# A change to a kernel

A Trainium2 kernel in raw Bass. Each change is traced through the code before it is run; then its result is given, and at the end why.

## The inputs

From the reference program:

~~~python
kernel_name = 'mk_flamingo_gated_d4_seqx_r4_73cd3e'
~~~

The reference program's inputs, by name, type and shape:

~~~text
x: float32 [16, 128, 256]
ctx_1024: float32 [16, 128, 256]
mask_BxSxS2_ik1: int32 [16, 128, 128]
g_xattn: float32 [4]
g_ffn: float32 [4]
L0_ffn_norm1_w: float32 [256]
L0_ffn_Wq: float32 [256, 256]
L0_ffn_Wk: float32 [256, 64]
L0_ffn_Wv: float32 [256, 64]
L0_ffn_Wo: float32 [256, 256]
L0_ffn_norm2_w: float32 [256]
L0_ffn_router_w: float32 [256, 8]
L0_ffn_router_b: float32 [8]
L0_ffn_W1: float32 [8, 256, 1024]
L0_ffn_b1: float32 [8, 1024]
L0_ffn_W2: float32 [8, 256, 1024]
L0_ffn_b2: float32 [8, 1024]
L0_ffn_W3: float32 [8, 1024, 256]
L0_ffn_b3: float32 [8, 256]
L1_xattn_Wq: float32 [256, 256]
L1_xattn_bq: float32 [256]
L1_xattn_Wk: float32 [256, 256]
L1_xattn_bk: float32 [256]
L1_xattn_Wv: float32 [256, 256]
L1_xattn_bv: float32 [256]
L1_xattn_Wo: float32 [256, 256]
L1_xattn_bo: float32 [256]
L1_ffn_sg_w: float32 [512, 256]
L1_ffn_su_w: float32 [512, 256]
L1_ffn_sd_w: float32 [256, 512]
L1_ffn_router_w: float32 [8, 256]
L1_ffn_routing_bias: float32 [8]
L1_ffn_wg: float32 [8, 512, 256]
L1_ffn_wu: float32 [8, 512, 256]
L1_ffn_wd: float32 [8, 256, 512]
L2_xattn_w_sim: float32 [768]
L2_xattn_b_sim: float32 [1]
L2_xattn_W_qv: float32 [1024, 256]
L2_xattn_b_qv: float32 [256]
L2_ffn_clip_x: float32 [1]
L2_ffn_clip_down: float32 [1]
L2_ffn_w_gate: float32 [704, 256]
L2_ffn_w_up: float32 [704, 256]
L2_ffn_w_down: float32 [256, 704]
L3_xattn_gamma: float32 [256]
L3_xattn_beta: float32 [256]
L3_ffn_Wg: float32 [4, 256]
L3_ffn_bg: float32 [4]
L3_ffn_Wi: float32 [1024, 256]
L3_ffn_Wo: float32 [256, 1024]
L3_ffn_A: float32 [4, 4, 256]
L3_ffn_B: float32 [4, 1024, 4]
~~~

## The kernel

This version passes the check below. Parts that the changes do not touch are left out, as marked.

~~~python
from contextlib import ExitStack
import numpy as np
import concourse.bass as bass
from concourse import mybir
ALU = mybir.AluOpType
ACT = mybir.ActivationFunctionType
AX = mybir.AxisListType.X
F32 = mybir.dt.float32
BF16 = mybir.dt.bfloat16
F32R = mybir.dt.float32r
I32 = mybir.dt.int32
U32 = mybir.dt.uint32
B, S, D = 16, 128, 256
P = 128
# ... lines 15 to 23 left out
BANK = 512
# ... lines 25 to 60 left out
def build(nc, I, out):
# ... lines 62 to 64 left out
    def sb_in(ctx, name, shape, dt=F32):
        return ctx.enter_context(nc.sbuf_tensor(name, shape, dt))
# ... lines 67 to 76 left out
    with top:
# ... lines 78 to 86 left out
        PS = top.enter_context(nc.psum_tensor("PS", [P, NB, BANK], F32))
# ... lines 88 to 130 left out
        def pair_bank(i, dt):
            v = PS[:, i, :]
            if dt == BF16:
                v = v.bitcast(BF16)[:, 0:BANK]
# ... lines 135 to 267 left out
        def project(tag, W, sources, jobs_of, ones=None, loads=(), combine=None, on_pool=None):
            BLOCKS = T // BANK
# ... lines 270 to 274 left out
            with nc.Block() as block:
# ... lines 276 to 282 left out
                def _(pe):
                    if loads:
                        pe.wait_ge(s_ld, 16 * len(loads))
                    for j, (n, (src, at, cols, r, eng, _)) in enumerate(jobs):
                        if j >= NB:
                            pe.wait_ge(s_dve if jobs[j - NB][1][4] == "dve" else s_act, emptied(j - NB))
                        for k in range(KD):
                            if r is None:
                                ins = nc.tensor.matmul(PS[:, j % NB, :], W[:, k, at:at + cols],
                                                       sources[src][:, k, n * BANK:(n + 1) * BANK],
                                                       start=(k == 0), stop=(k == KD - 1))
                            else:
                                tok = n * BANK + r * S
# ... lines 296 to 330 left out
        def cols_job(src, at, dst, c, n, bias=None):
            def empty(bank):
                target = dst[:, c, n * BANK:(n + 1) * BANK]
# ... lines 334 to 337 left out
        def values_job(src, at, V, heads, n, r, bias=None):
            def empty(bank):
                target = V[:, n * (BANK // S) + r, :, 0:DH]
# ... lines 341 to 345 left out
        def decay_layer():
            with ExitStack() as c:
                SQ = sb_in(c, "l0x_SQ", [P, B, D])
                R = sb_in(c, "l0x_R", [P, B, D])
# ... lines 350 to 386 left out
        def attention_core(tag, QT, KT, V, AO, groups, causal):
            with ExitStack() as c:
                ER, PR, KR = 4, 2, 3
                KBD = sb_in(c, f"{tag}_KBD", [P, KR, 4, P])
                E = sb_in(c, f"{tag}_E", [P, ER, 2 * BANK])
                PT = sb_in(c, f"{tag}_PT", [P, PR, 2 * BANK])
# ... lines 393 to 395 left out
                OS = sb_in(c, f"{tag}_OS", [P, BANK])
# ... lines 397 to 533 left out
        def l0_attention():
            with ExitStack() as c:
                new_zt(c)
                AO = sb_in(c, "l0a_AO", [P, B, D])
                with ExitStack() as c2:
# ... lines 539 to 541 left out
                    with ExitStack() as c3:
# ... lines 543 to 645 left out
                        project("l0a_qkv", W[:, :, :], [ZT], lambda n: (
                            [cols_job(0, 0, QT, k, n) for k in range(KD)]
                            + [cols_job(0, D, KT, k, n) for k in range(KD)]
                            + [values_job(0, 2 * D, V, NG, n, r) for r in range(BANK // S)]), ones=V[:, :, :, DH],
# ... lines 650 to 713 left out
        class KeysValues:
# ... lines 715 to 717 left out
            def __init__(self, tag, lo, hi):
                self.lo, self.hi = lo, hi
                self.s_full, self.s_out = sem(f"{tag}_full"), sem(f"{tag}_out")
            def bank(self, u):
                return PS[:, 4 + u % 4, :]
            def pe(self, pe, lo, hi):
                for u in range(lo, hi):
                    what, n = self.UNITS[u]
                    if u - self.lo >= 4:
                        pe.wait_ge(self.s_out, u - self.lo - 3)
                    for k in range(KD):
                        if what == "k":
                            block, c = n // KD, n % KD
                            ins = nc.tensor.matmul(self.bank(u), l1["WKV"][:, k, c * P:(c + 1) * P],
                                                   CTXT[:, k, block * BANK:(block + 1) * BANK],
# ... lines 733 to 737 left out
            def act(self, act, lo, hi):
                for u in range(lo, hi):
                    what, n = self.UNITS[u]
                    act.wait_ge(self.s_full, u - self.lo + 1)
                    if what == "k":
                        block, c = n // KD, n % KD
                        ins = nc.scalar.activation(l1["KT"][:, c, block * BANK:(block + 1) * BANK], self.bank(u),
# ... lines 745 to 748 left out
                    ins.then_inc(self.s_out, 1)
            def end(self, eng):
                eng.wait_ge(self.s_out, self.hi - self.lo)
        def l1_queries(QT, WO, BO):
            GR, GB = 4, 4
            with ExitStack() as c:
# ... lines 755 to 764 left out
                with nc.Block() as block:
# ... lines 766 to 815 left out
                    def _(act):
# ... lines 817 to 829 left out
                        def queries(g):
                            for k in range(KD):
                                act.wait_ge(s_q, KD * g + k + 1)
                                nc.scalar.activation(QT[:, k, g * BANK:(g + 1) * BANK], qb(k), ACT.Identity,
# ... lines 834 to 843 left out
                    def _(pe):
                        kv.pe(pe, kv.lo, kv.hi)
                        kv.end(pe)
                        for g in range(GR):
# ... lines 848 to 859 left out
                            for k in range(KD):
                                if g >= 1:
                                    pe.wait_ge(s_qt, KD * (g - 1) + k + 1)
                                for j in range(KD):
                                    ins = nc.tensor.matmul(qb(k), WQ[:, j, k * P:(k + 1) * P],
                                                           ZT[:, j, g * BANK:(g + 1) * BANK],
# ... lines 866 to 1211 left out
        class ExpertWeights:
            def __init__(self, c, tag, FF, WUP, WDOWN, TE, bias):
                self.FF, self.WUP, self.WDOWN, self.TE, self.bias = FF, WUP, WDOWN, TE, bias
                self.U = sb_in(c, f"{tag}_U", [P, 2, KD, 2, FF])
                self.DN = sb_in(c, f"{tag}_DN", [P, 2, FF // P, D])
                if bias:
                    self.BU = sb_in(c, f"{tag}_BU", [P, 2, 2, FF // P])
                    self.BROW = sb_in(c, f"{tag}_BROW", [P, 2 * P], F32R)
                    self.PICK = sb_in(c, f"{tag}_PICK", [P, NARROW, FF // P], F32R)
# ... lines 1221 to 1244 left out
        def expert_tiles(tag, weights, TAB, fill=None, place=None):
            FF, bias, U, DN = weights.FF, weights.bias, weights.U, weights.DN
            s_up, s_down = weights.s_up, weights.s_down
            NF = FF // P
            RING = 4
            assert NF % RING == 0
# ... lines 1251 to 1254 left out
            R = lambda t: 2 if big(t) else 1
# ... lines 1256 to 1258 left out
            units = [(t, f) for t in range(tiles) for f in (range(NF) if big(t) else range(0, NF, 2))]
# ... lines 1260 to 1266 left out
            for u, (t, f) in enumerate(units):
                if not big(t):
                    turn_at.setdefault(divmod(NF * t + f + 2, NF), []).append(u)
                split_at.setdefault(divmod(NF * t + f + (1 if big(t) else 3), NF), []).append(u)
            with ExitStack() as c:
# ... lines 1272 to 1281 left out
                SG = place[:, at[0]:at[1]].rearrange("p (f s) -> p f s", f=RING)
                HR = place[:, at[1]:at[2]].rearrange("p (f s) -> p f s", f=RING)
                Y = place[:, at[2]:at[3]].rearrange("p (j r d) -> p j r d", j=2, r=2)
                HH = sb_in(c, f"{tag}_HH", [P, 2, NF, SLOTS], F32R)
                HL = sb_in(c, f"{tag}_HL", [P, 2, NF, SLOTS], F32R)
# ... lines 1287 to 1291 left out
                (s_uh, s_ul, s_dh, s_dl, s_turn, s_ch, s_cl, s_up_done, s_silu, s_hr, s_ht, s_hh, s_hl, s_y,
# ... lines 1293 to 1298 left out
                yb = lambda t: PS[:, 6 + t % 2, 0:R(t) * D].rearrange("p (r d) -> p r d", d=D)
                cols_v = lambda t: tb(t)[:, 0:KD * R(t) * P].rearrange("p (k s) -> p k s", k=KD)
                count = lambda t, f: NF * t + f
                turned = lambda u: sum(1 for q in range(u + 1) if not big(units[q][0]))
                with nc.Block(no_gpsimd_drain=True) as block:
                    @block.sync
                    def _(sp):
# ... lines 1306 to 1311 left out
                        for t in range(tiles):
                            if t >= 2:
# ... lines 1314 to 1316 left out
                                if bias and big(t):
                                    sp.wait_ge(s_hr, first_unit(t - 1))
# ... lines 1319 to 1327 left out
                    def _(pe):
# ... lines 1329 to 1337 left out
                        def up(t, f):
# ... lines 1339 to 1344 left out
                            if u >= 4 and units[u][1] == f:
                                if big(units[u - 4][0]):
                                    pe.wait_ge(s_hr, u - 3)
                                else:
                                    pe.wait_ge(s_hl, u - 3)
# ... lines 1350 to 1369 left out
                        def turn_hidden(u):
                            pe.wait_ge(s_hr, u + 1)
                            for h in range(2):
                                ins = nc.tensor.transpose(pair(hb(u))[:, h, 0:P], HR[:, u % 4, h * P:(h + 1) * P], IDENT)
                            ins.then_inc(s_ht, 1)
                        def down(t, f):
# ... lines 1376 to 1379 left out
                            pe.wait_ge(s_hl, at_unit[t, f] + 1)
                            if f == 0 and t >= 2:
                                pe.wait_ge(s_ycopy, t - 1)
                            for r in range(R(t)):
                                for p, (h, w) in enumerate(((HH, DH), (HH, DL), (HL, DH))):
                                    ins = nc.tensor.matmul(yb(t)[:, r, :], h[:, t % 2, f, r * P:(r + 1) * P],
                                                           w[:, f % RING, :],
                                                           start=(f == 0 and r == 0 and p == 0),
                                                           stop=(f == NF - 1 and r == R(t) - 1 and p == 2),
                                                           skip_group_check=True)
                            ins.then_inc(s_y, 1)
# ... lines 1391 to 1394 left out
                        for t in range(tiles + 1):
                            for f in range(NF):
# ... lines 1397 to 1402 left out
                                if f == NF // 2 and t + 1 < tiles:
                                    turn(t + 1)
                    @block.scalar
                    def _(act):
                        def up_high(n):
                            t, f = divmod(n, NF)
# ... lines 1409 to 1415 left out
                        def down_high(n):
                            t, f = divmod(n, NF)
                            if 0 <= t < tiles:
                                if f == 0:
                                    act.wait_ge(s_down[t % 2], 16 * (t // 2 + 1))
                                if n >= RING:
                                    act.wait_ge(s_y, n - RING + 1)
                                nc.scalar.copy(DH[:, f % RING, :], DN[:, t % 2, f, :]).then_inc(s_dh, 1)
                        def silu(u):
                            t, f = units[u]
                            if u >= 4:
                                act.wait_ge(s_hr, u - 3)
                            if big(t):
                                act.wait_ge(s_up_done, count(t, f) + 1)
                                kw = dict(bias=BU[:, t % 2, 0, f:f + 1]) if bias else {}
                                ins = nc.scalar.activation(SG[:, u % 4, :], hb(u)[:, 0:SLOTS], ACT.Silu, **kw)
                            else:
                                act.wait_ge(s_up_done, count(t, f) + 2)
                                ins = nc.scalar.activation(pair(SG[:, u % 4, :]), pair(hb(u))[:, :, 0:P], ACT.Silu)
                            ins.then_inc(s_silu, 1)
                        def hidden_high(u):
                            t, f = units[u]
                            if t >= 2:
                                act.wait_ge(s_y, count(t - 2, f) + (1 if big(t) else 2))
                            if big(t):
                                act.wait_ge(s_hr, u + 1)
                                ins = nc.scalar.copy(HH[:, t % 2, f, :], HR[:, u % 4, :])
# ... lines 1443 to 1449 left out
                        def out_rows(t):
                            act.wait_ge(s_y, count(t + 1, 0))
                            if t >= 2:
                                act.wait_ge(s_store[t % 2], rows_upto(t - 2))
                            nc.scalar.copy(Y[:, t % 2, 0:R(t), :], yb(t)).then_inc(s_ycopy, 1)
# ... lines 1455 to 1459 left out
                        for t in range(tiles + 1):
                            for f in range(NF):
# ... lines 1462 to 1469 left out
                                if f == NF // 2 and t + 1 < tiles:
# ... lines 1471 to 1474 left out
                    def _(dve):
                        def up_low(n):
                            t, f = divmod(n, NF)
# ... lines 1478 to 1485 left out
                        def hidden(u):
                            t, f = units[u]
                            dve.wait_ge(s_silu, u + 1)
                            if u >= 4:
                                dve.wait_ge(s_hl, u - 3)
                            if not big(t):
                                ins = nc.vector.tensor_tensor(pair(HR[:, u % 4, :]), pair(hb(u))[:, :, P:2 * P],
                                                              pair(SG[:, u % 4, :]), ALU.mult)
                            elif bias:
                                ins = nc.vector.scalar_tensor_tensor(
                                    out=HR[:, u % 4, :], in0=hb(u)[:, SLOTS:2 * SLOTS], scalar=BU[:, t % 2, 1, f:f + 1],
                                    in1=SG[:, u % 4, :], op0=ALU.add, op1=ALU.mult)
                            else:
                                ins = nc.vector.tensor_tensor(HR[:, u % 4, :], hb(u)[:, SLOTS:2 * SLOTS],
                                                              SG[:, u % 4, :], ALU.mult)
                            ins.then_inc(s_hr, 1)
                        def hidden_low(u):
                            t, f = units[u]
                            dve.wait_ge(s_hh, u + 1)
                            if big(t):
                                ins = nc.vector.tensor_tensor(HL[:, t % 2, f, :], HR[:, u % 4, :],
# ... lines 1507 to 1510 left out
                            ins.then_inc(s_hl, 1)
# ... lines 1512 to 1515 left out
                        def out_rows(t):
                            dve.wait_ge(s_y, count(t + 1, 0))
# ... lines 1518 to 1520 left out
                            nc.vector.tensor_tensor(
                                Y[:, t % 2, 0:R(t), :], yb(t),
# ... lines 1523 to 1527 left out
                        for t in range(tiles + 1):
                            for f in range(NF):
# ... lines 1530 to 1536 left out
                                if f == NF // 2 and t + 1 < tiles:
# ... lines 1538 to 1541 left out
                    def _(pool):
# ... lines 1543 to 1559 left out
                        PUT = max(3, NF // 2)
                        for t in range(3):
                            gather(t)
                        for t in range(tiles):
                            for f in range(NF):
# ... lines 1565 to 1574 left out
        class Combine:
            RING = 8
# ... lines 1577 to 1623 left out
                    s_w, s_st, s_sd, s_n, s_tr, s_zt, s_one, s_kv, s_braw, s_brow = (
                        sem(f"l0m_{n}") for n in ("w", "steps", "sd", "normed", "turned", "zt", "ones", "kv_loaded",
                                                  "bias_loaded", "bias_parts"))
                    with nc.Block() as block:
                        @block.sync
                        def _(sp):
                            sp.dma_start(N2[:, :], I["norm2_rows"]).then_inc(s_w, 16)
                            sp.dma_start(RB[:, :], I["l0_rb_rows"]).then_inc(s_w, 16)
                            sp.dma_start(RW[:, :, :],
                                         I["L0_ffn_router_w"].rearrange("(k p) n -> p k n", p=P)).then_inc(s_w, 16)
                            for i, w in enumerate("kv"):
                                sp.dma_start(l1["WKV"][:, :, i * D:(i + 1) * D],
                                             I[f"l1_w{w}_t"].rearrange("(k p) n -> p k n", p=P)).then_inc(s_kv, 16)
                            sp.dma_start(l1["BC"][:, :, :], I["l1_bias_cols"]).then_inc(s_kv, 16)
                            sp.dma_start(BRAW[:, :], I["l0_b12_by_chunk"]).then_inc(s_braw, 16)
                            sp.wait_ge(s_w, 48)
                            sp.wait_ge(s_kv, 48)
                        @block.gpsimd
                        def _(pool):
                            nc.gpsimd.memset(l1["V"][:, :, :, DH], 1.0).then_inc(s_one, 1)
                            pool.wait_ge(s_braw, 16)
                            nc.gpsimd.tensor_copy(weights.BROW[:, :], BRAW[:, :]).then_inc(s_brow, 1)
                            pool.wait_ge(s_brow, 1)
                            nc.gpsimd.tensor_tensor(weights.BROW[64:P, :], BRAW[64:P, :],
                                                    weights.BROW[64:P, :].bitcast(F32), ALU.subtract).then_inc(s_brow, 1)
                            pool.wait_ge(s_brow, 2)
                        @block.scalar
                        def _(act):
                            act.wait_ge(s_st, 1)
                            nc.scalar.activation(SMALL[:, 2, :], SMALL[:, 1, :], ACT.Sqrt).then_inc(s_sd, 1)
                            for i in range(B // 2):
                                act.wait_ge(s_tr, i + 1)
                                nc.scalar.copy(pair_target(ZT, i), pair_bank(i, F32)).then_inc(s_zt, 1)
                        @block.tensor
                        def _(pe):
                            for i in range(B // 2):
                                pe.wait_ge(s_n, 2 * i + 2)
                                turn_pair(i, XN, IDENT).then_inc(s_tr, 1)
                        @block.vector
                        def _(dve):
                            nc.vector.tensor_scalar(SMALL[:, 1, :], SMALL[:, 0, :], 1.0 / D, RMS_EPS,
                                                    ALU.mult, ALU.add).then_inc(s_st, 1)
                            dve.wait_ge(s_sd, 1)
                            nc.vector.reciprocal(SMALL[:, 3, :], SMALL[:, 2, :]).then_inc(s_st, 1)
                            dve.wait_ge(s_st, 2)
                            dve.wait_ge(s_w, 48)
                            for b in range(B):
                                nc.vector.scalar_tensor_tensor(out=XN[:, b, :], in0=Z[:, b, :],
                                                               scalar=SMALL[:, 3, b:b + 1], in1=N2[:, :],
                                                               op0=ALU.mult, op1=ALU.mult).then_inc(s_n, 1)
                    route("l0m_r", RW, RB[:, :], "softmax", 4, W12, XN, TAB, TE, weights, kv)
                expert_tiles("l0m_e", weights, TAB, kv, Z.rearrange("p b d -> p (b d)"))
        def l1_moe():
            l2_tiles()
            with ExitStack() as c:
                W12 = sb_in(c, "l1m_W12", [P, 2, B])
                TAB = SlotTables(c, "l1m")
                TE = sb_in(c, "l1m_TE", [P, ROUTED], I32)
                new_zt(c)
                shared = SharedExpert(c, "l1m_sh", 512, 5)
                with ExitStack() as c1:
                    weights = ExpertWeights(c1, "l1m_e", 512, I["l1_up"], I["l1_down"], TE, None)
                    with ExitStack() as c2:
                        RW = sb_in(c2, "l1m_RW", [P, KD, 8])
                        RB = sb_in(c2, "l1m_RB", [P, 8])
                        SU = sb_in(c2, "l1m_SU", [P, KD, 2, 512])
                        SD = sb_in(c2, "l1m_SD", [P, 4, D])
                        layernorm("l1m_ln", have_stats=True, turned=True, loads=[
                            (RB[:, :], I["l1_rb_rows"]),
                            (RW[:, :, :], I["l1_rw_t"].rearrange("(k p) n -> p k n", p=P)),
                            (SU[:, :, :, :], I["l1_shared_up"]), (SD[:, :, :], I["l1_shared_down"])])
                        route("l1m_r", RW, RB[:, :], "sigmoid", 5, W12, Z, TAB, TE, weights)
                        shared.run("l1m_sh1", 0, B // 2, split=(SU, SD))
                    expert_tiles("l1m_e", weights, TAB)
                combine = Combine(c, "l1m_c", W12)
                shared.run("l1m_sh2", B // 2, B, on_sp=combine.load, combine=combine)
        class SharedExpert:
            def __init__(self, c, tag, FF, gate):
                self.FF, self.gate = FF, gate
                self.UH, self.UL = (sb_in(c, f"{tag}_U{n}", [P, KD, 2, FF], F32R) for n in "HL")
# ... lines 1704 to 1717 stand in the diff
                        sem(f"{tag}_{n}") for n in ("weights_high", "weights_low", "cols_high", "cols_low",
                                                    "up_done", "silu", "hidden", "hidden_high", "hidden_low",
                                                    "down_done", "out"))
                    units = [(n, f) for n in range(BLOCKS) for f in range(NF)]
                    cols = lambda n: ZT[:, :, lo * S + n * TOK:lo * S + (n + 1) * TOK]
                    hb = lambda u, a: PS[:, 2 * (u % 3) + a, 0:TOK]
                    yb = lambda b: PS[:, 6 + b % 2, 0:D]
                    with nc.Block() as block:
                        @block.sync
                        def _(sp):
                            if on_sp is not None:
                                on_sp(sp)
                        @block.tensor
                        def _(pe):
                            def down(n):
                                for r in range(R):
                                    b = n * R + r
                                    if r == 0:
                                        pe.wait_ge(s_hh, NF * (n + 1))
                                        pe.wait_ge(s_hl, NF * (n + 1))
                                        if split:
                                            pe.wait_ge(s_wh, KD + 1)
                                            pe.wait_ge(s_wl, KD + 1)
                                    if b >= 2:
                                        pe.wait_ge(s_out, b - 1)
                                    passes = [(h, w, f) for f in range(NF) for h, w in ((HH, DH), (HH, DL), (HL, DH))]
                                    for p, (h, w, f) in enumerate(passes):
                                        ins = nc.tensor.matmul(yb(b), h[:, n % 2, f, r * P:(r + 1) * P], w[:, f, :],
                                                               start=(p == 0), stop=(p == len(passes) - 1))
                                    ins.then_inc(s_y, 1)
                            for u, (n, f) in enumerate(units):
                                if f == 0:
                                    pe.wait_ge(s_ch, n + 1)
                                    pe.wait_ge(s_cl, n + 1)
                                if u == 0 and split:
                                    pe.wait_ge(s_wh, KD)
                                    pe.wait_ge(s_wl, KD)
                                if u >= 3:
                                    pe.wait_ge(s_hr, u - 2)
                                for a in range(2):
                                    passes = [(w, x, k) for k in range(KD) for w, x in ((UH, CH), (UH, CL), (UL, CH))]
                                    for p, (w, x, k) in enumerate(passes):
                                        ins = nc.tensor.matmul(hb(u, a), w[:, k, a, f * P:(f + 1) * P], x[:, n % 2, k, :],
                                                               start=(p == 0), stop=(p == len(passes) - 1))
                                ins.then_inc(s_up, 1)
                                if f == 1 and n >= 1:
                                    down(n - 1)
                            down(BLOCKS - 1)
                        @block.scalar
                        def _(act):
                            def cols_high(n):
                                if n >= 2:
                                    act.wait_ge(s_up, NF * (n - 1))
                                nc.scalar.copy(CH[:, n % 2, :, :], cols(n)).then_inc(s_ch, 1)
                            def hidden_high(u):
                                n, f = units[u]
                                act.wait_ge(s_hr, u + 1)
                                if n >= 2 and f == 0:
                                    act.wait_ge(s_y, R * (n - 1))
                                nc.scalar.copy(HH[:, n % 2, f, :], HR[:, u % 2, :]).then_inc(s_hh, 1)
                            cols_high(0)
                            if split:
                                for k in range(KD):
                                    nc.scalar.copy(UH[:, k, :, :], split[0][:, k, :, :]).then_inc(s_wh, 1)
                                nc.scalar.copy(DH[:, :, :], split[1][:, :, :]).then_inc(s_wh, 1)
# ... lines 1783 to 1789 stand in the diff
                                if f == 0 and n + 1 < BLOCKS:
                                    cols_high(n + 1)
                            hidden_high(len(units) - 1)
                        @block.vector
                        def _(dve):
                            def cols_low(n):
                                dve.wait_ge(s_ch, n + 1)
                                nc.vector.tensor_tensor(CL[:, n % 2, :, :], cols(n), CH[:, n % 2, :, :].bitcast(F32),
                                                        ALU.subtract).then_inc(s_cl, 1)
                            def hidden_low(u):
                                n, f = units[u]
                                dve.wait_ge(s_hh, u + 1)
                                nc.vector.tensor_tensor(HL[:, n % 2, f, :], HR[:, u % 2, :],
                                                        HH[:, n % 2, f, :].bitcast(F32), ALU.subtract).then_inc(s_hl, 1)
                            def out(b):
                                dve.wait_ge(s_y, b + 1)
                                nc.vector.scalar_tensor_tensor(out=X[:, lo + b, :], in0=yb(b),
                                                               scalar=GATES[:, self.gate:self.gate + 1],
                                                               in1=X[:, lo + b, :], op0=ALU.mult,
                                                               op1=ALU.add).then_inc(s_out, 1)
                            cols_low(0)
                            if split:
                                for k in range(KD):
                                    dve.wait_ge(s_wh, k + 1)
                                    nc.vector.tensor_tensor(UL[:, k, :, :], split[0][:, k, :, :],
                                                            UH[:, k, :, :].bitcast(F32), ALU.subtract).then_inc(s_wl, 1)
                                dve.wait_ge(s_wh, KD + 1)
                                nc.vector.tensor_tensor(DL[:, :, :], split[1][:, :, :], DH[:, :, :].bitcast(F32),
                                                        ALU.subtract).then_inc(s_wl, 1)
                            done, combined = 0, 0
                            for u, (n, f) in enumerate(units):
                                dve.wait_ge(s_silu, u + 1)
                                if u >= 2:
                                    dve.wait_ge(s_hl, u - 1)
                                nc.vector.tensor_tensor(HR[:, u % 2, :], hb(u, 1), SG[:, u % 2, :],
                                                        ALU.mult).then_inc(s_hr, 1)
                                if u >= 1:
                                    hidden_low(u - 1)
                                if f == 0 and n + 1 < BLOCKS:
                                    cols_low(n + 1)
                                if f == 2 and n >= 1:
                                    for r in range(R):
                                        out((n - 1) * R + r)
                                    done = n * R
                                if combine is not None and combined < lo + done:
                                    if combined >= lo:
                                        dve.wait_ge(s_out, combined - lo + 1)
                                    combine.sequence(dve, combined)
                                    combined += 1
                            hidden_low(len(units) - 1)
                            for r in range(R):
                                out((BLOCKS - 1) * R + r)
                            if combine is not None:
                                dve.wait_ge(s_out, BLOCKS * R)
                                for b in range(combined, B):
                                    combine.sequence(dve, b)
                                combine.end(dve)
        def rows_softmax(tag, QT, extra_col, E, NMAX, mask=None, scale=1.0):
            with ExitStack() as c:
                RS = sb_in(c, f"{tag}_RS", [P, 2, B])
                LG = sb_in(c, f"{tag}_LG", [P, 4, S]) if mask else None
                s_s, s_max, s_exp, s_u, s_rec, s_e, s_m = (
                    sem(f"{tag}_{n}") for n in ("scores", "max", "exp", "extra", "recip", "softmax", "masked"))
                W = S + (1 if extra_col else 0)
                with nc.Block() as block:
                    @block.tensor
                    def _(pe):
                        for b in range(B):
                            if b >= 4:
                                pe.wait_ge(s_exp, b - 3)
                            tok = slice(b * S, (b + 1) * S)
                            for k in range(KD):
                                ins = nc.tensor.matmul(PS[:, b % 4, 0:S], QT[:, k, tok], CTXT[:, k, tok],
                                                       start=(k == 0), stop=(k == KD - 1), skip_group_check=True)
                            if extra_col:
                                for k in range(KD):
                                    ins = nc.tensor.matmul(PS[:, b % 4, S:S + 1], ZT[:, k, tok], extra_col[0][:, k, :],
                                                           start=(k == 0), stop=(k == KD - 1), skip_group_check=True)
                            ins.then_inc(s_s, 1)
                    @block.vector
                    def _(dve):
                        for b in range(B):
                            dve.wait_ge(s_s, b + 1)
                            logits = PS[:, b % 4, 0:S]
                            if extra_col:
                                nc.vector.tensor_copy(extra_col[1][:, b:b + 1], PS[:, b % 4, S:S + 1]).then_inc(s_u, 1)
                            if mask:
                                if b >= 4:
                                    dve.wait_ge(s_exp, b - 3)
                                nc.vector.scalar_tensor_tensor(out=LG[:, b % 4, :], in0=logits, scalar=scale,
                                                               in1=mask[0][:, b, :], op0=ALU.mult,
                                                               op1=ALU.mult).then_inc(s_m, 1)
                                dve.wait_ge(s_m, 2 * b + 1)
                                logits = LG[:, b % 4, :]
                                nc.vector.tensor_tensor(logits, logits, mask[1][:, b, :], ALU.add).then_inc(s_m, 1)
                                dve.wait_ge(s_m, 2 * b + 2)
                            nc.vector.tensor_reduce(NMAX[:, b:b + 1], logits, AX, ALU.max,
                                                    negate=True).then_inc(s_max, 1)
                        dve.wait_ge(s_exp, B)
# ... lines 1889 to 1948 left out
        def l2_attention():
# ... lines 1950 to 1953 left out
            with ExitStack() as c:
# ... lines 1955 to 1989 left out
                with nc.Block() as block:
# ... lines 1991 to 2253 left out
                    def _(dve):
# ... lines 2255 to 2301 left out
                        WR, WD, WS, CL, PM, SX = (f2[n] for n in ("WR", "WD", "WS", "CL", "PM", "SX"))
# ... lines 2303 to 2426 left out
        def l2_ffn():
            CL, SX, FS, SD, UPT, DNT = (f2[n] for n in ("CL", "SX", "FS", "SD", "UPT", "DNT"))
            NBLK, BT = T // BANK, BANK // P
            with ExitStack() as c:
# ... lines 2431 to 2435 left out
                SG = f2["WD"][:, :, 0:BANK]
# ... lines 2437 to 2444 left out
                (s_rn, s_zr, s_zc, s_zw, s_zt, s_ze, s_g, s_s, s_h, s_m, s_0, s_hl, s_ha, s_hs, s_hr, s_hc, s_hwd, s_hwa, s_o,
# ... lines 2446 to 2449 left out
                cols = lambda n: slice(n * BANK, (n + 1) * BANK)
# ... lines 2451 to 2457 left out
                with nc.Block() as block:
# ... lines 2459 to 2497 left out
                    def _(act):
# ... lines 2499 to 2510 left out
                        def silu(u):
# ... lines 2512 to 2515 left out
                            nc.scalar.activation(SG[0:m, u % 2, :], gate(u), ACT.Silu, scale=FS[0:m, ch:ch + 1]).then_inc(s_s, 1)
# ... lines 2517 to 2534 left out
                        for n in range(NBLK):
                            for q in range(4):
                                part = piece(H, n, q)
                                nc.scalar.activation(part, part, ACT.Identity, scale=SH[0:part.shape[0], 1:2],
                                                     bias=RND[0:part.shape[0], 0:1]).then_inc(s_hr, 1)
# ... lines 2540 to 2544 left out
                    def _(pool):
                        nc.gpsimd.memset(RNDN[:, :], -ROUND).then_inc(s_rn, 1)
                        pool.wait_ge(s_hl, 1)
# ... lines 2548 to 2552 left out
                    def _(dve):
# ... lines 2554 to 2558 left out
                        def hidden(u):
# ... lines 2560 to 2562 left out
                            nc.vector.scalar_tensor_tensor(out=H[0:m, ch, cols(n)], in0=upper(u),
                                                           scalar=FS[0:m, NC2 + ch:NC2 + ch + 1], in1=SG[0:m, u % 2, :],
# ... lines 2565 to 2571 left out
                        def clip_h(n, q):
                            part = piece(H, n, q)
                            dve.wait_ge(s_hr, 4 * n + q + 1)
# ... lines 2575 to 2601 left out
                        nc.vector.tensor_reduce(HX[:, 0:1], HM[:, :], AX, ALU.max).then_inc(s_hl, 1)
# ... lines 2603 to 2620 left out
        def l3_attention():
            HEAD, PARTS = 4, 4
            PB = B // PARTS
            with ExitStack() as c:
# ... lines 2625 to 2637 left out
                (s_gl, s_st, s_var, s_sd, s_ok, s_zd, s_za, s_ng, s_gb, s_tr, s_ztd, s_zta, s_s, s_max, s_sh, s_exp, s_rec,
                 s_etr, s_et, s_f, s_y, s_ys, s_hat, s_gm, s_xb, s_x, s_xst) = (sem(f"l3a_{n}") for n in names_)
# ... lines 2640 to 2647 left out
                with nc.Block() as block:
# ... lines 2649 to 2655 left out
                    def _(pe):
# ... lines 2657 to 2678 left out
                        def rows(b):
                            pe.wait_ge(s_et, b + 1)
                            if b >= 2:
                                pe.wait_ge(s_y, b - 1)
# ... lines 2683 to 2693 left out
                    def _(act):
# ... lines 2695 to 2708 left out
                        def copy_rows(b):
                            act.wait_ge(s_f, b + 1)
                            act.wait_ge(s_rec, b + 1)
                            nc.scalar.mul(Y[:, b, :], fbank(b), RS[:, 1, b:b + 1]).then_inc(s_y, 1)
# ... lines 2713 to 2740 left out
                    def _(dve):
# ... lines 2742 to 2765 left out
                        def y_stats(b):
                            dve.wait_ge(s_y, b + 1)
# ... lines 2768 to 2803 left out
        def l3_ffn():
            FF, E4, RK = 1024, 4, 4
            NF = FF // P
            NBK, R = T // BANK, BANK // P
            FIRST = R
            RING, HELD = 6, 4
            RS = 2 * 32 + E4 * RK
            NG3 = E4 + E4 * RK
            with ExitStack() as c:
                new_zt(c)
                WI = sb_in(c, "l3f_WI", [P, KD, FF])
                WO = sb_in(c, "l3f_WO", [P, NF, D])
                WIH, WIL = (sb_in(c, f"l3f_WI{n}", [P, KD, FF], F32R) for n in "HL")
                WOH, WOL = (sb_in(c, f"l3f_WO{n}", [P, NF, D], F32R) for n in "HL")
                BM = sb_in(c, "l3f_BM", [RS, FF])
                BMS = sb_in(c, "l3f_BMS", [RS, FF], F32R)
# ... lines 2820 to 2835 left out
                CH, CL = (sb_in(c, f"l3f_C{n}", [P, 2, KD, BANK], F32R) for n in "HL")
                HH, HL = (sb_in(c, f"l3f_H{n}", [P, RING, BANK], F32R) for n in "HL")
                HA = lambda u: WI.rearrange("p k f -> p (k f)")[:, (u % HELD) * BANK:(u % HELD + 1) * BANK]
                WB = sb_in(c, "l3f_WB", [P, T])
                zrow = Z.rearrange("p b d -> p (b d)")
                HB = lambda u: zrow[:, (u % HELD) * BANK:(u % HELD + 1) * BANK]
                HR = lambda u: zrow[:, (HELD + u % HELD) * BANK:(HELD + u % HELD + 1) * BANK]
# ... lines 2843 to 2847 left out
                (s_ld, s_wi, s_wo, s_st, s_xs, s_var, s_sd, s_ok, s_zd, s_za, s_tr, s_ztd, s_zta, s_l, s_lg, s_ex, s_one, s_lo,
                 s_wh, s_bh, s_wl, s_bl, s_dg, s_pc, s_cp, s_ch, s_cl, s_p1, s_p2, s_h1, s_h2, s_h, s_hh, s_hl, s_o, s_x,
                 s_gw, s_out, s_rt) = (sem(f"l3f_{n}") for n in names_)
                units = [(n, f) for n in range(NBK) for f in range(NF)]
# ... lines 2852 to 2862 left out
                with nc.Block() as block:
                    @block.sync
                    def _(sp):
# ... lines 2866 to 2870 left out
                        for n in range(NBK):
                            sp.wait_ge(s_x, R * (n + 1))
                            sp.dma_start(out[n * R:(n + 1) * R].rearrange("b s d -> s b d"),
                                         X[:, n * R:(n + 1) * R, :]).then_inc(s_out, 16)
                        sp.wait_ge(s_out, 16 * NBK)
                    @block.tensor
                    def _(pe):
# ... lines 2878 to 2909 left out
                        def first(u):
# ... lines 2911 to 2923 left out
                            nc.tensor.matmul(PS[:, u % 4, :], BMS[:, f * P:(f + 1) * P],
                                             LT[:, 0, n * BANK:(n + 1) * BANK],
                                             start=False, stop=True, skip_group_check=True).then_inc(s_p1, 1)
                        def second(u):
                            n, f = units[u]
                            pe.wait_ge(s_h1, u + 1)
                            nc.tensor.matmul(PS[:, u % 4, :], BMS[:, f * P:(f + 1) * P],
                                             LT[:, 1, n * BANK:(n + 1) * BANK], start=False, stop=True,
                                             skip_group_check=True).then_inc(s_p2, 1)
                        def down(u):
                            n, f = units[u]
                            pe.wait_ge(s_hh, u + 1)
                            pe.wait_ge(s_hl, u + 1)
# ... lines 2937 to 2942 left out
                            for r in range(R):
                                for p, (h, w) in enumerate(((HH, WOH), (HH, WOL), (HL, WOH))):
                                    ins = nc.tensor.matmul(rows_bank(n, r), h[:, u % RING, r * P:(r + 1) * P],
                                                           w[:, f, :], start=(f == 0 and r % 2 == 0 and p == 0),
                                                           stop=(f == NF - 1 and r % 2 == 1 and p == 2),
# ... lines 2948 to 2975 left out
                    def _(act):
# ... lines 2977 to 2989 left out
                        def cols_high(n):
                            act.wait_ge(s_ztd, n + 1)
                            act.wait_ge(s_zta, n + 1)
                            if n >= 2:
                                act.wait_ge(s_p1, NF * (n - 1))
                            nc.scalar.copy(CH[:, n % 2, :, :], ZT[:, :, n * BANK:(n + 1) * BANK]).then_inc(s_ch, 1)
                        def copy_piece(q):
                            n, what = q // 3, q % 3
                            act.wait_ge(s_pc, q + 1)
                            cols = slice(n * BANK, (n + 1) * BANK)
# ... lines 3000 to 3008 left out
                        def hidden_high(u):
# ... lines 3010 to 3012 left out
                            nc.scalar.copy(HH[:, u % RING, :], HR(u)).then_inc(s_hh, 1)
# ... lines 3014 to 3049 left out
                    def _(pool):
# ... lines 3051 to 3068 left out
                        for u in range(N):
                            pool.wait_ge(s_h1, u + 1)
                            pool.wait_ge(s_h2, u + 1)
                            if u >= HELD:
                                pool.wait_ge(s_hl, u - HELD + 1)
                            nc.gpsimd.tensor_tensor(HR(u), HA(u), HB(u), ALU.add).then_inc(s_h, 1)
# ... lines 3075 to 3077 left out
                    def _(dve):
# ... lines 3079 to 3147 left out
                        def cols_low(n):
                            dve.wait_ge(s_ch, n + 1)
                            nc.vector.tensor_tensor(CL[:, n % 2, :, :], ZT[:, :, n * BANK:(n + 1) * BANK],
                                                    CH[:, n % 2, :, :].bitcast(F32), ALU.subtract).then_inc(s_cl, 1)
                        def read(u):
# ... lines 3153 to 3158 left out
                            nc.vector.scalar_tensor_tensor(out=HB(u), in0=PS[:, u % 4, :], scalar=0.0,
                                                           in1=WB[:, n * BANK:(n + 1) * BANK],
                                                           op0=ALU.max, op1=ALU.mult).then_inc(s_h2, 1)
                        def hidden_low(u):
                            dve.wait_ge(s_hh, u + 1)
                            nc.vector.tensor_tensor(HL[:, u % RING, :], HR(u), HH[:, u % RING, :].bitcast(F32),
                                                    ALU.subtract).then_inc(s_hl, 1)
                        def rows(n):
                            dve.wait_ge(s_o, NF * (n + 1))
# ... lines 3168 to 3196 left out
                        for u in range(N + 4):
# ... lines 3198 to 3214 left out
                            if 8 <= u < N + 4 and (u - 6) % NF == 0 and u >= 8 + 6:
                                rows((u - 6) // NF - 1)
# ... lines 3217 to 3303 left out
~~~

## The check

Each version is built for the chip and then run in the instruction-level simulator with its race detector on. The run must end, and the outputs must be finite and agree with the reference within bounds. A version can fail by a data race, a semaphore race, a deadlock, NaN or inf, wrong values, a read of memory that it has not written, or a refusal by the build. The simulator fills memory that was never written with NaN and refuses most reads of bytes that still belong to an earlier tile.

## Change 1, to the kernel above

~~~diff
--- before.py
+++ after.py
@@ -1704,14 +1704,14 @@
                 self.DH, self.DL = (sb_in(c, f"{tag}_D{n}", [P, FF // P, D], F32R) for n in "HL")
             def run(self, tag, lo, hi, split=None, on_sp=None, combine=None):
                 UH, UL, DH, DL = self.UH, self.UL, self.DH, self.DL
-                NF, TOK = self.FF // P, 256
+                NF, TOK = self.FF // P, BANK
                 R = TOK // P
                 BLOCKS = (hi - lo) // R
                 with ExitStack() as c:
                     CH = sb_in(c, f"{tag}_CH", [P, 2, KD, TOK], F32R)
                     CL = sb_in(c, f"{tag}_CL", [P, 2, KD, TOK], F32R)
                     SG = sb_in(c, f"{tag}_SG", [P, 2, TOK])
-                    HR = sb_in(c, f"{tag}_HR", [P, 2, TOK])
+                    HR = SG
                     HH = sb_in(c, f"{tag}_HH", [P, 2, NF, TOK], F32R)
                     HL = sb_in(c, f"{tag}_HL", [P, 2, NF, TOK], F32R)
                     s_wh, s_wl, s_ch, s_cl, s_up, s_silu, s_hr, s_hh, s_hl, s_y, s_out = (
@@ -1783,7 +1783,7 @@
                             for u, (n, f) in enumerate(units):
                                 act.wait_ge(s_up, u + 1)
                                 if u >= 2:
-                                    act.wait_ge(s_hr, u - 1)
+                                    act.wait_ge(s_hl, u - 1)
                                 nc.scalar.activation(SG[:, u % 2, :], hb(u, 0), ACT.Silu).then_inc(s_silu, 1)
                                 if u >= 1:
                                     hidden_high(u - 1)
~~~

### Trace

1. The hunks, in the diff's order.
 - `TOK = BANK`: 256 becomes 512. R goes 2 to 4, BLOCKS from 4 to 2 for each run of 8 rows; NF = 512 // 128 = 4, so there are 8 units. CH, CL, SG, HH, HL and the ranges of `hb` and `cols` widen.
 - `HR = SG`: the product buffer becomes the silu buffer, two slots of 512.
 - Scalar: the silu wait moves from `s_hr` to `s_hl`, with the same value u-1.

2. PSUM shapes. `hb = lambda u, a: PS[:, 2 * (u % 3) + a, 0:TOK]` now covers 512 fp32, exactly one 2 KiB bank, in banks 0 to 5. The moving operand has 512 columns, which the Trainium skill's tensor engine page gives as the maximum, with an output of one bank. `yb` keeps banks 6 and 7. Column ranges: lo = 0 gives tokens 0..512 and 512..1024; lo = 8 gives 1024..2048. All lie within 16*128 = 2048.

3. Is the aliased buffer safe? DVE writes `HR[:, u % 2, :]` from `hb(u, 1)` and `SG[:, u % 2, :]`, with input and output at identical addresses, element for element, and one PSUM input. It follows `dve.wait_ge(s_silu, u + 1)`. hidden_high(u) waits `s_hr` u+1, and hidden_low(u) waits `s_hh` u+1. The next writer of slot u%2 is silu(u+2), which now waits `s_hl` >= u+1, that is, hidden_low(u) complete, hence hidden_high(u) too. For u = 2 the value is 1: hidden_low(0). No reader is overrun.

4. Does the new scalar wait make a cycle? silu(2) needs s_hl 1. hidden_low(0) sits in DVE trip 1 after HR(1), needing silu(1) and hidden_high(0); ACT issues both before trip 2. silu(5) needs s_hl 4: hidden_low(3) in DVE trip 4, needing silu(4) and hidden_high(3), both in ACT trip 4. These waits are met in turn.

5. PE reuse of `hb`: up(3) waits `s_hr` >= 1, so HR(0), and before it silu(0), have read banks 0 and 1. up(5) waits s_hr 3. With only two blocks, `if n >= 2` never fires for CH or HH; slots n % 2 are each used once.

6. What does R = 4 do to the down projection? PE runs units 0 to 5 with `if f == 1 and n >= 1: down(n - 1)`. The first call is at u = 5 (n = 1, f = 1), after up(5): down(0), now with b = 0, 1, 2, 3. Its first waits are `s_hh` >= 4 and `s_hl` >= 4, met by hidden_high(3) and hidden_low(3) in trips 4. The split copies are issued before the unit loops, so those waits close too. b = 0 goes to bank 6 and b = 1 to bank 7. At b = 2, `if b >= 2: pe.wait_ge(s_out, b - 1)` asks for s_out >= 1.

7. Who increments s_out? Only `out(b)` on DVE. It is called at `if f == 2 and n >= 1`, first at u = 6, and after the loop. Trip 6 opens with `dve.wait_ge(s_silu, u + 1)`, value 7. silu(6) on ACT opens with `act.wait_ge(s_up, u + 1)`, value 7. The seventh `s_up` increment comes from up(6) on PE, which stands behind the unfinished down(0) in PE's queue. So PE waits for out(0), DVE waits for silu(6), ACT waits for up(6), and up(6) waits behind PE's own wait.

8. Was this cycle absent before? With R = 2, down(0) held b = 0 and 1, which skip the wait. down(1), at u = 9, asked s_out 1 and 2, given by out(0) and out(1) at u = 6. It closed by two rows of slack, exactly the two `yb` banks; four rows exceed them.

9. Could another path raise s_out? The combine code only waits on it, and the first run, `l1m_sh1`, has combine None. The trailing `out` loop lies behind the same DVE trips. The semaphore is named per tag and no other increment is printed.

10. Space: CH and CL grow by 8 KiB together, HH and HL by 16 KiB, and SG with HR stay at 4 KiB, so about 24 KiB more per partition. The allocations of `l2_tiles` and others are left out, so no total can be formed.

11. Ranking. The aliasing and its moved wait hold. The certain fault is the three-engine cycle in the first shared run at unit 5, independent of schedule. Nothing printed fails before it; a space refusal remains unproven. The forecast is a deadlock.

Verdict before the run: it deadlocks (chance of passing: 3 in 100).

### Result

The version deadlocked.

~~~text
DeadlockException: Deadlock detected!
simulate(): machine quiescent with 40 timeline(s) still parked — deadlock:
  core 0 I-14596: parked on SemWait { wait: SyncWait { sync_type: semaphore, id: 142, ant_name: Some("l1m_sh1_out"), wait_mode: sem_ge_imm, wait_value: Some(1), wait_reg: None }, receive_overhead_ns: 29 }
  core 0 I-14
~~~

## Trying a fix

Step 7 found this cycle: `l1m_sh1_out` is `s_out`, and wait value 1 is PE's `b - 1` at b = 2 in `down(0)`. The message is cut after it. The repair tried here lets DVE reach `out(0)` without up(6); trip 5 is a place whose inputs precede `down(0)`.

~~~diff
--- before.py
+++ after.py
@@ -1828,5 +1828,5 @@
                                 if f == 0 and n + 1 < BLOCKS:
                                     cols_low(n + 1)
-                                if f == 2 and n >= 1:
+                                if f == 1 and n >= 1:
                                     for r in range(R):
                                         out((n - 1) * R + r)
~~~

DVE trip 5 needs only up(5), silu(5) and hidden_high(4), none behind `down(0)`; then out(0) to out(3) alternate with PE over banks 6 and 7. The final down(1) asks 3 to 6 of `s_out`: four are given in trip 5, the rest after the loop. No buffer grows, and the first run was already being simulated, so space passed. The left-out `combine.sequence` waits, one call per trip, are the main remaining risk. Chance of passing: 90 in 100.

The patched version passed the check.

The pass confirms that both shared runs end with right values; the patched version was not run on a chip. It cures the fault: 512-column tiles, `HR = SG` and its moved wait stay. DVE now waits for down(0)'s rows before HR(6), but HR(6) already needs up(6), which PE issues after `down(0)`. Trip 5 also waits on `s_y`, which the forecast's "needs only" omits, and by the printed waits trip 4 would have served too (not run). The remark on `combine.sequence` rests on left-out lines.

## Why change 1 failed

In-order queues decide it: a wait can end only if the increment it counts needs nothing queued behind that wait on the same engine. The rule follows from each engine taking its own stream in order; the cycle is read from the code's waits. Before the change, each `down(n)` wrote only as many rows as there are output banks.

A chip would hang too (not run): the Trainium skill's page on hangs lists unsatisfiable semaphore waits as a cause.

The trace in hindsight. The forecast was right, and by the real cause; steps 6 and 7 decide it. Step 9's claim that "The combine code only waits on it" covers Combine lines that are left out, but `l1m_sh1` runs with combine None, so the deadlock does not rest on it. Step 10's open space doubt is settled: the version was built and simulated as far as this wait. The patched version's pass bears out steps 3 to 5, since the aliased buffer and the moved wait stand in it.

To carry over. When a change enlarges the rows handled per block, count the rows one call writes against the output banks, and check that the wait for a freed bank can be met by a reader which does not itself need work queued later on the waiting engine.
